# A change to a kernel

A Trainium2 kernel in raw Bass. Each change is traced through the code before it is run; then its result is given, and at the end why.

## The inputs

The reference program's inputs, by name, type and shape:

~~~text
x: float32 [64, 128, 64]
adj: float32 [64, 128, 128]
L0_gnn_W1: float32 [150, 64]
L0_gnn_b1: float32 [64]
L0_gnn_W2: float32 [64, 64]
L0_gnn_b2: float32 [64]
L1_gnn_weight: float32 [4, 1, 64, 64]
L1_gnn_bias: float32 [1, 1, 64]
~~~

## The kernel

This version passes the check below. Parts that the changes do not touch are left out, as marked.

~~~python
import numpy as np
import concourse.bass as bass
from concourse import mybir
from contextlib import ExitStack
B, N, F = 64, 128, 64
W = N + F
NRBF = 150
LOG2 = float(np.log(2.0))
EPS = 1e-5
TILES = N // 2
OCT = 8
OCTETS = TILES // OCT
FIX = 3
KEYS = N - 2 * FIX
CAPS = [56, 38, 32,
        26, 22, 18, 18, 16, 16, 16, 14, 14, 14, 12, 12, 12, 12, 12] + 12 * [10] + 15 * [8] + 14 * [6] + 5 * [4]
assert len(CAPS) == TILES
GROUPS = B // 8
# ... lines 19 to 22 left out
UC = OCT * 128
SETS = [(0, FIX), (FIX, OCT - FIX)] + [(OCT * o, OCT) for o in range(1, OCTETS)]
LEVELS = []
SET_END = []
ITEMS = 0
for n, (first, size) in enumerate(SETS):
    caps = CAPS[first:first + size]
    levels = list(range(caps[0] // 2))
    if n == len(SETS) - 1:
        levels = levels[:1] + levels[:0:-1]
    for lev in levels:
        live = sum(c > 2 * lev for c in caps)
        LEVELS.append((n, lev, live, ITEMS))
        ITEMS += live
    SET_END.append(ITEMS)
UNITS = ITEMS // OCT
assert ITEMS == OCT * UNITS and UNITS % 2 == 0
SIZES = [2, 2, 3, 2, 3, 4, 4, 8, 8, 8]
# ... lines 41 to 49 stand in the diff
    for n, lev, live, at in LEVELS:
        a, b = max(at, lo), min(at + live, hi)
        if a >= b:
            continue
        tile = SETS[n][0] + a - at
        if out and out[-1][2:4] == (b - a, tile) and out[-1][4] + out[-1][1] == lev:
            out[-1] = (out[-1][0], out[-1][1] + 1, *out[-1][2:])
        else:
            out.append((a, 1, b - a, tile, lev))
    return out
TEAMS = [(0, 1, 2), (3, 4), (5, 6), (7,)] + [(t, t + 1) for t in range(8, TILES, 2)]
ROUNDS = []
NEEDED = []
for bk in range(NBLK):
    want = sorted({(2 * lev // 8, tile) for _, n, live, first, lev0 in runs_of_block(bk)
                   for lev in range(lev0, lev0 + n) for tile in range(first, first + live)})
    for k, tile in want:
        team = next(m for m in TEAMS if tile in m)
        for j in range(k + 1):
            if (team, j) not in ROUNDS:
                ROUNDS.append((team, j))
    NEEDED.append(max(ROUNDS.index((next(m for m in TEAMS if tile in m), k)) for k, tile in want) + 1)
    NEEDED[bk] = max(NEEDED[max(0, bk - 1):])
assert all(CAPS[m[0]] <= 8 * sum(r[0] == m for r in ROUNDS) for m in TEAMS)
PASSES = [-(-c // 8) for c in CAPS]
KEY_ROUNDS = -(-KEYS // 8)
KEY_CHUNKS = [(0, 2), (2, 6), (6, 10), (10, KEY_ROUNDS)]
# ... lines 77 to 83 stand in the diff
    for bk, steps in ROUND_STEPS.items():
        if q in steps:
            todo = range(NEEDED[bk - 1], NEEDED[bk])
            n, at = len(steps), q - steps[0]
            out += todo[len(todo) * at // n:len(todo) * (at + 1) // n]
    return out
PARTS = 6
PROWS = UB * 2 * PARTS
ONES = 96
KROWS = ONES + 3
KCH = 3
BROWS = 65
ALWAYS = 63
DMAX = 3.0
ZMAX = 40.0
PMAX = 2.0 ** 60
GBLK = N // (2 * UB)
# ... lines 101 to 108 stand in the diff
DZ_SET = [n + 1 + 2 * (-(-SET_END[n] // OCT) > KEPT_STEP) for n in range(len(SETS))]
ISOLATED = 2.0 ** 20
def runs_of_unit(q):
    out = []
    for n, lev, live, at in LEVELS:
        a, b = max(at, OCT * q), min(at + live, OCT * q + OCT)
        if a < b:
            out.append((a - OCT * q, b - a, SETS[n][0] + a - at, lev == 0))
    return out
WCOLS = [("w1f", F), ("w2bd", 2 * F), ("w1bd", 2 * F), ("b1c", 1), ("b2c", 1), ("kbias", 1), ("zeros", 64),
         ("ident", 128), ("b2row", 2 * F), ("ncap", 128), ("twice", 64)]
GCOLS = [("kbase", KEYS), ("rfix", 2 * FIX), ("rbase", 1), ("gbase", B), ("nodes", N)]
def columns(table):
    at, out = 0, {}
    for name, size in table:
        out[name] = slice(at, at + size)
# ... lines 125 to 128 left out
def build(nc, vx, at, at16, c_w, c_q, c_g, c_l, c_e, out):
# ... lines 130 to 134 left out
    with ctx:
        def sb(name, shape, dt=f32):
            return ctx.enter_context(nc.sbuf_tensor(name, shape, dt))
        def pb(name, shape, dt=f32):
            return ctx.enter_context(nc.psum_tensor(name, shape, dt))
        def sem(name):
            return ctx.enter_context(nc.semaphore(name))
        V = sb("V", [128, TILES, W])
        LT = sb("LT", [128, B, N])
        PR = sb("PR", [128, TILES, 128])
        X = sb("X", [128, B, F])
        SRTF = sb("SRTF", [128, FIX, SLOTMAX])
        SRT = sb("SRT", [128, TILES - FIX, SLOTROW])
        D = sb("D", [128, ITEMS, 2])
        BUF = sb("BUF", [128, 2, OCT, UB * 2 * PARTS], bf16)
# ... lines 150 to 168 left out
        idx = sb("idx", [128, TILES - FIX], i32)
        rid = sb("rid", [128, B])
# ... lines 171 to 182 left out
        phalf = sb("phalf", [128, B])
        lnd = sb("lnd", [128, B])
        degr = sb("degr", [128, TILES])
        sqd = sb("sqd", [128, TILES])
        sqr = sb("sqr", [128, N])
        sq = sb("sq", [128, B])
        pos = sb("pos", [128, B])
        npos = sb("npos", [128, B])
        iso = sb("iso", [128, B])
        deg = sb("deg", [128, B])
        rdeg = sb("rdeg", [128, B])
        dinv = sb("dinv", [128, B])
# ... lines 195 to 198 left out
        onec = sb("onec", [128, 1])
# ... lines 200 to 221 left out
        E = cq[:, 0:UB * 128].bitcast(bf16).rearrange("p (u m) -> p u m", u=UB)
        identb = cq[:, UB * 128:].bitcast(bf16)
        EGb = SRT[:, :, :].rearrange("p t s -> p (t s)")[:, 0:KCH * UB * 64]
        EG = EGb.bitcast(bf16).rearrange("p (c u m) -> p c u m", c=KCH, u=UB)
# ... lines 226 to 235 left out
        e0, t0, h0, tq, phi0, zb = (cols[:, n:n + 1] for n in range(6))
        w1abs = junk[:, 0:128]
# ... lines 238 to 240 left out
        MASK = HALF.bitcast(bf16).rearrange("p (b i) -> p b i", b=B)
        VG = V[:, 0:OCT, 0:N]
        PERM = V[:, :, :].rearrange("p t w -> p (t w)")[:, 0:B * N].rearrange("p (b i) -> p b i", b=B)
        LOGS = PR[:, :, :].rearrange("p t (i b) -> p b t i", i=2)
        Z0 = pb("Z0", [128, UC])
        Z1 = pb("Z1", [128, UC])
        Z2 = pb("Z2", [128, UC])
        PTPf = pb("PTPf", [128, 512])
        PTP = PTPf[:, :].bitcast(bf16)
        PM = pb("PM", [128, 512])
        ROWS2 = Z2[:, 512:512 + 2 * F]
        QF = Z0[:, :].rearrange("p (b a c) -> p b a c", b=GR, a=2)
        QT = Z1[:, 0:512].rearrange("p (b i) -> p b i", b=GR // 2)
        Q3 = Z1[:, 512:1024].rearrange("p (b c) -> p b c", b=GR)
        Q2 = Z2[:, 0:512].rearrange("p (b c) -> p b c", b=GR)
        Q1 = Z2[:, 512:1024].rearrange("p (b c) -> p b c", b=GR)
        QO = PM[:, :].rearrange("p (b c) -> p b c", b=GR)
        names = """s_ptz s_blank s_ones s_mem s_pt0 s_cg s_w s_cst s_wabs s_diag s_setA s_setP s_rowA s_rowP
                   s_mask s_kt s_keyr s_krn s_rk s_sel s_idx s_rt s_xid s_x s_perm s_degr s_sqd s_sqr s_sqt s_sq
                   s_arg s_e s_z1 s_t s_h s_z2 s_y s_p s_run s_mx s_gath s_split s_parts s_ptt s_pt s_deg s_d s_di
# ... lines 261 to 264 left out
                   g_done g_root g_cut g_turn g_back""".split()
        S = {n: sem(n) for n in names}
# ... lines 267 to 269 left out
        block = ctx.enter_context(nc.Block())
        def sorted_slots(tile, tiles, lo, hi):
            if tile < FIX:
                return SRTF[:, tile:tile + tiles, lo:hi]
            return SRT[:, tile - FIX:tile - FIX + tiles, lo:hi]
        def gather(engine, eng, bk):
            engine.wait_ge(S["s_mx"], NEEDED[bk])
            for at, n, live, tile, lev in runs_of_block(bk):
                last = eng.tensor_copy(
                    D[:, at:at + n * live, :].rearrange("p (n t) s -> p n t s", n=n),
                    sorted_slots(tile, live, 2 * lev, 2 * lev + 2 * n).rearrange("p t (n s) -> p n t s", n=n))
            return last
        def block_views(k, units, first):
            shape, items = "p (u r) s -> p u r s", OCT * units
            return (BUF[:, k, :, 0:2 * PARTS * units].rearrange("p r (u a s) -> p a u r s", u=units, a=PARTS),
                    D[:, first:first + items, :].rearrange(shape, u=units),
                    dd[:, 0:items, :].rearrange(shape, u=units), r1[:, 0:items, :].rearrange(shape, u=units),
                    dl[:, 0:items, :].rearrange(shape, u=units))
# ... lines 288 to 299 left out
        @block.sync
        def _(sp):
# ... lines 302 to 307 left out
            for n in range(1, len(SETS)):
                first, size = SETS[n]
                sp.wait_ge(s_row[n], 16 * size)
                sp.dma_start(LT[:, 8 * n - 8:8 * n, :], at[:, 8 * n - 8:8 * n, :]).then_inc(s_adjn[n - 1], 16)
                for a in range(first, first + size):
# ... lines 313 to 318 left out
            with sp.If(general != 0):
                sp.wait_ge(S["s_x"], 16 * (1 + 2 * (TILES - FIX)))
# ... lines 321 to 328 left out
            for n, (g, lo, hi) in enumerate(PIECES):
                sp.wait_ge(S["s_fin"], n + 1)
                graphs = slice(GR * g + lo, GR * g + hi)
                sp.dma_start(out[graphs, :, :].rearrange("b i c -> i b c"), X[:, graphs, :]).then_inc(S["s_out"], 16)
            sp.wait_ge(S["s_out"], len(PIECES) * 16)
        @block.scalar
        def _(act):
# ... lines 336 to 338 left out
            def copy(dst, src):
                return nc.scalar.activation(dst, src, ACT.Copy)
            act.wait_ge(S["s_w"], 16)
            nc.scalar.activation(e0, kbias, ACT.Exp).then_inc(S["s_setA"], 1)
            act.wait_ge(S["s_rowP"], 1)
            act.wait_ge(S["s_mem"], 1)
            copy(b2rows[0:1, :], ROWS2[0:1, :]).then_inc(S["s_rowA"], 1)
            act.wait_ge(S["s_setP"], 1)
            copy(b2p[:, :], Z0[:, 0:1]).then_inc(S["s_setA"], 1)
            act.wait_ge(S["s_setP"], 2)
            nc.scalar.activation(t0, Z1[:, 0:1], ACT.Exp, bias=b1c).then_inc(S["s_setA"], 1)
            act.wait_ge(S["s_setA"], 3)
            nc.scalar.activation(h0, t0, ACT.Ln, bias=1.0).then_inc(S["s_setA"], 1)
            act.wait_ge(S["s_rowP"], 2)
            copy(b2rows[32:33, :], ROWS2[32:33, :]).then_inc(S["s_rowA"], 1)
            act.wait_ge(S["s_setP"], 3)
            nc.scalar.activation(tq, Z1[:, 1:2], ACT.Exp, bias=b2p[:, :]).then_inc(S["s_setA"], 1)
            act.wait_ge(S["s_setA"], 5)
            nc.scalar.activation(phi0, tq, ACT.Ln, bias=1.0).then_inc(S["s_setA"], 1)
# ... lines 358 to 364 stand in the diff
                act.wait_ge(S["s_arg"], q + 1)
                nc.scalar.activation(e[:, k, :], Z0[:, :], ACT.Exp).then_inc(S["s_e"], 1)
            def exp_z1(q, k, first=False):
                act.wait_ge(S["s_z1"], q + 1)
                if not first:
                    act.wait_ge(S["s_h"], q)
                nc.scalar.activation(t[:, :], Z1[:, :], ACT.Exp).then_inc(S["s_t"], 1)
            def ln_z1(q, k):
                act.wait_ge(S["s_t"], q + 1)
                nc.scalar.activation(h[:, k, :], t[:, :], ACT.Ln, bias=1.0).then_inc(S["s_h"], 1)
            def exp_z2(q, k, wait=True):
                act.wait_ge(S["s_z2"], q + 1)
                if wait:
                    act.wait_ge(S["s_p"], q - 1)
                nc.scalar.activation(y[:, k, :], Z2[:, :], ACT.Exp).then_inc(S["s_y"], 1)
            for q in range(4):
                exp_rbf(q, q % 2)
                if q >= 1:
                    exp_z1(q - 1, (q - 1) % 2, first=q == 1)
# ... lines 384 to 395 left out
            with act.Fori(3, UNITS // 2 - 1) as m:
# ... lines 397 to 401 left out
            def logs(n):
                first, size = SETS[n]
                act.wait_ge(S["s_dz"], DZ_SET[n])
                nc.scalar.activation(PR[:, first:first + size, :], PR[:, first:first + size, :], ACT.Ln)\
                    .then_inc(S["s_lnp"], 1)
            for k in range(2):
                q = UNITS - 2 + k
# ... lines 409 to 414 left out
            exp_z1(UNITS - 1, 1)
            exp_z2(UNITS - 3, 1)
            ln_z1(UNITS - 1, 1)
            logs(4)
            exp_z2(UNITS - 2, 0)
            logs(5)
            exp_z2(UNITS - 1, 1)
# ... lines 422 to 425 left out
            with act.If(general != 0):
                with act.Fori(0, OCTETS * GBLK * GSTEPS) as m:
                    for c in range(KCH):
                        act.wait_ge(S["g_arg"], KCH * m + c + 1)
                        nc.scalar.activation(e[:, 0, :], Z0[:, :], ACT.Exp).then_inc(S["g_e"], 1)
# ... lines 431 to 460 left out
            def squares2(n):
                g, lo, hi = PIECES[n]
# ... lines 463 to 465 left out
                nc.scalar.activation(sq2[:, lo:hi, :], xc2[:, lo:hi, :], ACT.Square).then_inc(S["s_sq2"], 1)
# ... lines 467 to 493 left out
        @block.tensor
        def _(pe):
            def mm(o, w, r, start=True, stop=True):
                return nc.tensor.matmul(o, w, r, start=start, stop=stop)
            def keep_awake(n, bank=Z2):
                for _ in range(n):
                    mm(bank[:, 0:512], blank[:, 0:128], blank[:, :])
            def setup_rows(n):
                if n == 0:
                    pe.wait_ge(S["s_mem"], 1)
                    pe.wait_ge(S["s_w"], 16)
                else:
                    pe.wait_ge(S["s_rowA"], n)
                mm(ROWS2, nlw[:, :], w2bd, stop=False)
                last = mm(ROWS2, oner[0:1, :], b2row, start=False, stop=n == 0)
                if n:
                    k = 32 * n - 31
                    last = mm(ROWS2, negb[0:k, :], b2rows[0:k, :], start=False)
                last.then_inc(S["s_rowP"], 1)
            def setup_bias():
                mm(Z0[:, 0:1], w2bd, nl2[:, :], stop=False)
                mm(Z0[:, 0:1], ident, b2c, start=False).then_inc(S["s_setP"], 1)
            def setup_layer1():
                pe.wait_ge(S["s_setA"], 1)
# ... lines 518 to 524 stand in the diff
            def setup_counts():
                pe.wait_ge(S["s_diag"], 1)
                mm(Z1[:, 512:576], ncap, diag[:, :]).then_inc(S["s_setP"], 1)
            def zero_counts(c):
                pe.wait_ge(S["s_mask"], c + 1)
                for b in range(8 * c, 8 * c + 8):
                    last = mm(PM[0:64, 0:128], Zc[:, 63 - b:127 - b], MASK[:, b, :], start=b == 0, stop=b == B - 1)
                if c == 7:
                    last.then_inc(S["s_kt"], 1)
            def select_rows(c):
                first, behind = CHUNK_TILES[c]
                pe.wait_ge(S["s_rk"], c + 1)
                if c:
                    pe.wait_ge(S["s_idx"], c)
                mm(PM[:, 0:behind - first], lower, RW[:, 2 * first:2 * behind:2], stop=False)
                mm(PM[:, 0:behind - first], upper, RW[:, 2 * first + 1:2 * behind:2], start=False)\
                    .then_inc(S["s_sel"], 1)
            def transpose_rows():
                pe.wait_ge(S["s_idx"], len(KEY_CHUNKS))
                nc.tensor.transpose(PM[:, 0:64], RW[:, :], ident[0:64, 0:64]).then_inc(S["s_rt"], 1)
            def transpose_roots():
                pe.wait_ge(S["s_sqr"], 1)
                pe.wait_ge(S["s_pt"], NBLK)
                mm(PTPf[:, 0:64], sqr[:, :], cw[:, WCOL["twice"]]).then_inc(S["s_sqt"], 1)
            def row_degrees(lo, hi):
                pe.wait_ge(S["s_xid"], 1)
                for b in range(lo, hi):
                    if b == lo or b % 8 == 0:
                        pe.wait_ge(s_adjn[b // 8], 16)
                    last = mm(PM[:, b:b + 1], LT[:, b, :], onec[:, :])
                return last
            def args(q, first=False):
                bk = max(n for n in range(NBLK) if STARTS[n] <= q)
                u, k = q - STARTS[bk], bk % 2
                if not first:
                    pe.wait_ge(S["s_e"], q)
                if u == 0:
                    pe.wait_ge(S["s_pt"], bk + 1)
                for c in range(2):
                    last = mm(Z0[:, 512 * c:512 * c + 512], E[0:KROWS, u, :],
                              PT[0:KROWS, k, 512 * c:512 * c + 512])
                last.then_inc(S["s_arg"], 1)
            def quarters(z, lower, upper, m, start=True):
                mm(z[0:64, 0:512], lower, m[0:64, 0:512], start=start)
                mm(z[64:128, 0:512], upper, m[64:128, 0:512], start=start)
                mm(z[64:128, 512:1024], lower, m[0:64, 512:1024], start=start)
                return mm(z[0:64, 512:1024], upper, m[64:128, 512:1024], start=start)
            def layer1(q):
                pe.wait_ge(S["s_e"], q + 1)
                pe.wait_ge(S["s_t"], q)
                quarters(Z1, w1f[0:64, :], w1f[64:128, :], e[:, q % 2, :]).then_inc(S["s_z1"], 1)
            def layer2(q):
                pe.wait_ge(S["s_y"], q)
                for c in range(2):
                    mm(Z2[:, 512 * c:512 * c + 512], b2rows[:, :], ones3[:, :], stop=False)
                pe.wait_ge(S["s_h"], q + 1)
                quarters(Z2, w2bd[0:64, 0:64], w2bd[64:128, 64:128], h[:, q % 2, :], start=False)\
                    .then_inc(S["s_z2"], 1)
            def transpose_block(bk):
                pe.wait_ge(S["s_split"], bk + 1)
                if bk:
                    pe.wait_ge(S["s_pt"], bk)
                rows = 2 * PARTS * SIZES[bk]
                for r in range(OCT):
                    last = nc.tensor.transpose(PTP[0:rows, 128 * r:128 * r + 128], BUF[:, bk % 2, r, 0:rows],
# ... lines 590 to 633 stand in the diff
                if q >= 2:
# ... lines 635 to 650 stand in the diff
            pe.wait_ge(S["s_lnp"], len(SETS))
            pe.wait_ge(S["s_wl2"], 1)
            pe.wait_ge(S["s_fl"], 1)
            general = pe.value_load(flag[0:1, 0:1])
            with pe.If(general != 0):
                pe.wait_ge(S["g_x"], 32)
                with pe.Fori(0, OCTETS * GBLK) as n:
                    pe.wait_ge(S["g_split"], n + 1)
                    for r in range(OCT):
                        last = nc.tensor.transpose(PTP[0:PROWS, 128 * r:128 * r + 128], BUF[:, 0, r, :], identb)
                    last.then_inc(S["g_tr"], 1)
                    pe.wait_ge(S["g_pt"], n + 1)
                    for u in range(GSTEPS):
                        m = GSTEPS * n + u
                        pe.wait_ge(S["g_acc"], m + 1)
                        for c in range(KCH):
                            if c:
                                pe.wait_ge(S["g_e"], KCH * m + c)
                            for a in range(2):
                                last = mm(Z0[:, 512 * a:512 * a + 512], EG[0:KROWS, c, u, :],
                                          PT[0:KROWS, 0, 512 * a:512 * a + 512])
                            last.then_inc(S["g_arg"], 1)
                            pe.wait_ge(S["g_e"], KCH * m + c + 1)
                            for a in range(2):
                                last = mm(Z1[:, 512 * a:512 * a + 512], w1bd0 if c == 0 else w1bdx[:, c - 1, :], e[:, 0, 512 * a:512 * a + 512],
                                          start=c == 0, stop=c == KCH - 1)
                        last.then_inc(S["g_z"], 1)
                        pe.wait_ge(S["g_h"], m + 1)
                        for a in range(2):
                            last = mm(Z2[:, 512 * a:512 * a + 512], w2bd, h[:, 0, 512 * a:512 * a + 512])
                        last.then_inc(S["g_z"], 1)
                for n in range(2 * LTB):
                    pe.wait_ge(S["g_cut"], n + 1)
                    for g in range(4):
                        last = nc.tensor.transpose(PM[:, 128 * g:128 * g + 128], LT[:, 4 * (n // 2) + g, :], ident)
                    last.then_inc(S["g_turn"], 1)
                pe.wait_ge(S["g_back"], 2 * LTB)
                pe.wait_ge(S["g_done"], 1)
            def fold(g):
# ... lines 690 to 693 left out
                for b in range(GR):
                    last = nc.tensor.transpose(QF[:, b, :, :].rearrange("p a c -> p (a c)"), LOGS[:, GR * g + b],
                                               ident)
                last.then_inc(S["s_fold"], 1)
            def term(o, g, w, what, lo=0, hi=GR):
                for b in range(lo, hi, 2):
                    last = mm(o[:, b:b + 2, :], x1t[:, g % 2, b // 2, :], wu[:, w, :], stop=what is None)
                    if what is not None:
                        mm(o[:, b, :], LT[:, GR * g + b, :], what[:, b, :], start=False, stop=False)
                        last = mm(o[:, b + 1, :], LT[:, GR * g + b + 1, :], what[:, b + 1, :], start=False)
                return last
            def transpose_x1(g):
                pe.wait_ge(S["s_x1"], g + 1)
                pe.wait_ge(S["s_perm"], g + 1)
                for b in range(0, GR, 2):
                    mm(QT[0:64, b // 2, :], x1s[:, g % 2, b, :], PERM[:, GR * g + b, :])
                    last = mm(QT[64:128, b // 2, :], x1s[:, g % 2, b + 1, :], PERM[:, GR * g + b + 1, :])
                last.then_inc(S["s_xt"], 1)
# ... lines 712 to 722 left out
            def make_result(n):
                g, lo, hi = PIECES[n]
# ... lines 725 to 729 left out
                term(QO if lo == 0 else Q3, g, 0, b1s, lo, hi).then_inc(S["s_l0"], 1)
            fold(0)
            keep_awake(10)
            fold(1)
            keep_awake(15)
# ... lines 735 to 752 left out
        @block.vector
        def _(dve):
# ... lines 755 to 766 left out
            def sort_round(i):
                team, k = ROUNDS[i]
                live = [a for a in team if CAPS[a] > 8 * k]
                n = max(m for m, (first, _) in enumerate(SETS) if first <= team[0])
                if k == 0:
                    dve.wait_ge(s_row[n], 32 if n == 0 else 16 * SETS[n][1])
                if k:
                    dve.wait_ge(S["s_mx"], ROUNDS.index((team, k - 1)) + 1)
# ... lines 775 to 777 left out
                for a in live:
                    last = V_.max(sorted_slots(a, 1, 8 * k, 8 * k + 8)[:, 0, :], V[:, a, 0:N])
                last.then_inc(S["s_mx"], 1)
            def split(bk):
                link(gather(dve, V_, bk))
                if bk >= 2:
                    dve.wait_ge(S["s_ptt"], bk - 1)
                dve.wait_ge(S["s_split"], bk)
                views = block_views(bk % 2, SIZES[bk], OCT * STARTS[bk])
                first_parts(V_, *views).then_inc(S["s_parts"], 1)
                dve.wait_ge(S["s_parts"], 2 * bk + 1)
                second_parts(V_, *views).then_inc(S["s_parts"], 1)
                dve.wait_ge(S["s_parts"], 2 * bk + 2)
                third_parts(V_, *views).then_inc(S["s_split"], 1)
# ... lines 792 to 797 left out
            def mask(c):
                dve.wait_ge(s_l16[c], 16)
                V_.tensor_scalar(MASK[:, 8 * c:8 * c + 8, :], MASK[:, 8 * c:8 * c + 8, :], 0.0, None, ALU.is_equal)\
                    .then_inc(S["s_mask"], 1)
# ... lines 802 to 807 left out
            def rank(r):
                if r:
                    link(V_.match_replace(KEY[:, :], SK[:, 8 * r - 8:8 * r], KEY[:, :], GONE))
                link(V_.max(SK[:, 8 * r:8 * r + 8], KEY[:, :]))
            def name_rows(c):
                lo, hi = 8 * KEY_CHUNKS[c][0], min(KEYS, 8 * KEY_CHUNKS[c][1])
                link(V_.tensor_scalar(KN[:, lo:hi], SK[:, lo:hi], 1.0 / 128, MAGIC, ALU.mult, ALU.add))
                link(V_.tensor_scalar(KN[:, lo:hi], KN[:, lo:hi], -MAGIC, 128.0, ALU.add, ALU.mult))
                dve.wait_ge(S["s_krn"], 1)
                V_.scalar_tensor_tensor(RW[:, 2 * FIX + lo:2 * FIX + hi], KN[:, lo:hi], rbase, SK[:, lo:hi],
                                        ALU.add, ALU.subtract).then_inc(S["s_rk"], 1)
            def row_indices(c):
                first, behind = CHUNK_TILES[c]
                dve.wait_ge(S["s_sel"], c + 1)
                V_.tensor_copy(idx[:, first - FIX:behind - FIX], PM[:, 0:behind - first]).then_inc(S["s_idx"], 1)
# ... lines 823 to 825 left out
            def permutation(g):
                dve.wait_ge(S["s_xid"], 1)
                dve.wait_ge(S["s_x"], 16 * (1 + 2 * (TILES - FIX)))
# ... lines 829 to 832 left out
            def ranked_roots():
                dve.wait_ge(S["s_mx"], len(ROUNDS))
                first = 0
                while first < TILES:
                    behind = first + 1
                    while first >= FIX and behind < TILES and PASSES[behind] == PASSES[first]:
                        behind += 1
                    last = V_.tensor_reduce(degr[:, first:behind],
                                            sorted_slots(first, behind - first, 0, 8 * PASSES[first]), AX.X, ALU.add)
                    first = behind
                link(last)
                V_.tensor_scalar(degr[:, :], degr[:, :], 1.2e-38, None, ALU.max).then_inc(S["s_degr"], 1)
            def spread_roots():
                dve.wait_ge(S["s_sqd"], 1)
                for i2 in range(2):
                    k = slice(64 * i2, 64 * i2 + 64)
                    last = V_.tensor_copy(sqr[k, i2::2], sqd[k, :])
                last.then_inc(S["s_sqr"], 1)
            def roots_by_graph():
                dve.wait_ge(S["s_sqt"], 1)
                V_.tensor_copy(sq[:, :], PTPf[:, 0:B]).then_inc(S["s_sq"], 1)
            def degrees():
                dve.wait_ge(S["s_deg"], 1)
                V_.tensor_scalar(pos[:, :], PM[:, 0:B], 0.0, None, ALU.is_gt)
                V_.tensor_scalar(npos[:, :], PM[:, 0:B], 0.0, None, ALU.is_le)
                link(V_.tensor_scalar(iso[:, :], PM[:, 0:B], 0.0, None, ALU.is_equal))
                link(V_.tensor_tensor(deg[:, :], PM[:, 0:B], pos[:, :], ALU.mult))
                link(V_.tensor_tensor(deg[:, :], deg[:, :], npos[:, :], ALU.add))
                link(V_.tensor_scalar(deg[:, :], deg[:, :], 1.2e-38, None, ALU.max))
                V_.reciprocal(rdeg[:, :], deg[:, :]).then_inc(S["s_d"], 1)
                dve.wait_ge(S["s_d"], 1)
# ... lines 864 to 894 left out
            def products_check(n):
                first, size = SETS[n]
                after_count()
                V_.tensor_scalar(junk[:, 0:128 * size], PR[:, first:first + size, :].rearrange("p t m -> p (t m)"),
                                 PMAX, 0.0, ALU.is_le, ALU.add, accum_out=okc[:, n:n + 1]).then_inc(S["s_dz"], 1)
            def check_all_but_last():
                dve.wait_ge(S["s_dz"], DZ_ALL - 1)
                dve.wait_ge(S["s_keyr"], 1)
                dve.wait_ge(S["s_setA"], 8)
                link(V_.tensor_reduce(flagc[0:64, 1:2], zsum[:, :], AX.X, ALU.add))
                link(V_.tensor_scalar(flagc[0:64, 1:2], flagc[0:64, 1:2], -1.0, float(N * N), ALU.mult, ALU.add))
                link(V_.tensor_scalar(zsum[:, :], zsum[:, :], float(N), None, ALU.is_ge))
                link(V_.tensor_reduce(zc[0:64, 3:4], zsum[:, :], AX.X, ALU.add))
                link(V_.scalar_tensor_tensor(zc[:, 0:1], b1c, -1.0, b1c, ALU.mult, ALU.max))
                link(V_.tensor_tensor(zc[:, 1:2], zb, zc[:, 0:1], ALU.add))
                link(V_.tensor_reduce(zc[:, 2:3], okc[:, 0:len(SETS) - 1], AX.X, ALU.add))
                link(V_.tensor_tensor(flagc[:, 3:4], flagc[:, 2:3], flagc[:, 1:2], ALU.add))
                link(V_.tensor_tensor(flagc[:, 5:6], flagc[:, 3:4], zc[:, 2:3], ALU.subtract))
                link(V_.scalar_tensor_tensor(flagc[:, 5:6], zc[:, 3:4], ISOLATED, flagc[:, 5:6], ALU.mult, ALU.add))
                link(V_.tensor_scalar(flagc[:, 4:5], flagc[:, 0:1], DMAX, None, ALU.is_le))
                link(V_.scalar_tensor_tensor(flagc[:, 6:7], zc[:, 1:2], ZMAX, flagc[:, 4:5], ALU.is_le, ALU.add))
                link(V_.tensor_tensor(flagc[:, 5:6], flagc[:, 5:6], flagc[:, 6:7], ALU.subtract))
                link(V_.tensor_scalar(flagc[:, 5:6], flagc[:, 5:6],
                                      float(2 + OCTETS * UC - 2 * ITEMS), None, ALU.add))
            for i in range(NEEDED[0]):
                sort_round(i)
# ... lines 921 to 975 stand in the diff
                    spread_roots()
                if q == UNITS - 8:
                    dve.wait_ge(S["s_wl"], 16)
                    monomial_weights()
                if q == UNITS - 7:
                    centred_weights()
                if q == KEPT_STEP:
                    kept_checks()
                if UNITS - 12 <= q < UNITS - 12 + GROUPS:
# ... lines 985 to 990 stand in the diff
                    dst = PR[:, tile:tile + live, :]
                    if runs_done:
                        dve.wait_ge(S["s_run"], runs_done)
                    if fresh:
                        ins = V_.tensor_scalar(dst, src, 1.0, None, ALU.add)
                    else:
                        ins = V_.scalar_tensor_tensor(dst, src, 1.0, dst, ALU.add, ALU.mult)
                    ins.then_inc(S["s_run"], 1)
                    runs_done += 1
                dve.wait_ge(S["s_run"], runs_done)
                V_.sem_inc(S["s_p"], 1)
                for n in range(len(SETS)):
                    if OCT * q < SET_END[n] <= OCT * q + OCT:
                        products_check(n)
            dve.wait_ge(S["s_dz"], DZ_ALL)
            V_.tensor_tensor(flagc[:, 7:8], flagc[:, 5:6], okc[:, len(SETS) - 1:], ALU.subtract)\
                .then_inc(S["s_chk"], 1)
# ... lines 1008 to 1014 stand in the diff
            with dve.If(general != 0):
                dve.wait_ge(S["s_lnp"], len(SETS))
                V_.memset(PR[:, :, :], 0.0).then_inc(S["g_acc"], 1)
                with dve.Fori(0, OCTETS) as o:
                    with dve.Fori(0, GBLK) as c:
                        n = GBLK * o + c
                        dve.wait_ge(S["g_load"], 32 * o + 32)
                        rows = VG.rearrange("p r (c u s) -> p c u r s", c=GBLK, u=UB)
                        V_.tensor_copy(D[:, 0:BI, :].rearrange("p (u r) s -> p u r s", u=UB), rows[:, c])\
                            .then_inc(S["g_d"], 1)
                        dve.wait_ge(S["g_tr"], n + 1)
                        V_.tensor_copy(PT[0:PROWS, 0, :], PTP[0:PROWS, :]).then_inc(S["g_pt"], 1)
                        with dve.Fori(0, GSTEPS) as u:
                            m = GSTEPS * n + u
                            for layer, (z, bias) in enumerate(((Z1, b1c), (Z2, b2p[:, :]))):
                                dve.wait_ge(S["g_z"], 2 * m + layer + 1)
# ... lines 1031 to 1046 left out
                for g in range(GROUPS):
                    last = V_.tensor_copy(PERM[:, GR * g:GR * g + GR, :],
                                          ident.unsqueeze(1).broadcast_to([128, GR, N]))
                last.then_inc(S["s_perm"], 1)
# ... lines 1051 to 1065 left out
            def centre(src, dst, k, lo=0, hi=GR):
                link(V_.tensor_reduce(sm[:, k, lo:hi], src, AX.X, ALU.add))
                return V_.scalar_tensor_tensor(dst, sm[:, k, lo:hi].unsqueeze(2).broadcast_to([128, hi - lo, F]),
                                               -1.0 / F, src, ALU.mult, ALU.add)
            def variance2(n):
                _, lo, hi = PIECES[n]
                dve.wait_ge(S["s_sq2"], n + 1)
                V_.tensor_reduce(vs[:, 1, lo:hi], sq2[:, lo:hi, :], AX.X, ALU.add).then_inc(S["s_vs2"], 1)
            def finish(n):
                g, lo, hi = PIECES[n]
                dve.wait_ge(S["s_rs2"], n + 1)
                V_.tensor_tensor(X[:, GR * g + lo:GR * g + hi, :], xc2[:, lo:hi, :],
                                 rs[:, 1, lo:hi].unsqueeze(2).broadcast_to([128, hi - lo, F]), ALU.mult)\
                    .then_inc(S["s_fin"], 1)
            def start2(n):
                g, lo, hi = PIECES[n]
# ... lines 1082 to 1086 left out
                V_.tensor_tensor(xc2[:, lo:hi, :], (QO if lo == 0 else Q3)[:, lo:hi, :],
                                 dinv[:, GR * g + lo:GR * g + hi].unsqueeze(2).broadcast_to([128, hi - lo, F]), ALU.mult)\
# ... lines 1089 to 1153 left out
        @block.gpsimd
        def _(pool):
# ... lines 1156 to 1158 left out
            G.memset(onec[:, :], 1.0)
# ... lines 1160 to 1176 left out
            def split(bk):
                if bk >= 2:
                    pool.wait_ge(S["s_ptt"], bk - 1)
                pool.wait_ge(S["s_split"], bk)
                views = block_views(bk % 2, SIZES[bk], OCT * STARTS[bk])
                first_parts(G, *views).then_inc(S["s_parts"], 1)
                pool.wait_ge(S["s_parts"], 2 * bk + 1)
                second_parts(G, *views).then_inc(S["s_parts"], 1)
                pool.wait_ge(S["s_parts"], 2 * bk + 2)
                third_parts(G, *views).then_inc(S["s_split"], 1)
            def diagonal():
                pool.wait_ge(S["s_setA"], 6)
                G.tensor_tensor(diag[:, :], ident[0:64, 0:64], phi0[0:64, :].broadcast_to([64, 64]), ALU.mult)\
                    .then_inc(S["s_diag"], 1)
            def gather_rows(first, behind):
                for a in range(first, behind):
                    for c, (lo, hi) in enumerate(CHUNK_TILES):
                        if lo <= a < hi and a in (first, lo):
                            pool.wait_ge(S["s_idx"], c + 1)
                    n = max(m for m, (lo, _) in enumerate(SETS) if lo <= a)
                    G.indirect_dma_start(V[:, a, :], None, vx_r,
                                         bass.IndirectOffsetOnAxis(ap=idx[:, a - FIX:a - FIX + 1], axis=0))\
                        .then_inc(s_row[n], 16)
            def block(bk):
                link(gather(pool, G, bk))
                if bk == NBLK - 1:
                    G.sem_inc(S["s_gath"], 1)
# ... lines 1204 to 1220 stand in the diff
            pool.wait_ge(S["s_fl"], 1)
            general = pool.value_load(flag[0:1, 0:1])
            with pool.If(general != 0):
                with pool.Fori(0, OCTETS * GBLK) as n:
                    pool.wait_ge(S["g_d"], n + 1)
                    views = block_views(0, UB, 0)
                    first_parts(G, *views).then_inc(S["g_parts"], 1)
                    pool.wait_ge(S["g_parts"], 2 * n + 1)
                    second_parts(G, *views).then_inc(S["g_parts"], 1)
                    pool.wait_ge(S["g_parts"], 2 * n + 2)
                    third_parts(G, *views).then_inc(S["g_split"], 1)
                pool.wait_ge(S["s_d"], 1)
                G.tensor_tensor(sq[:, :], deg[:, :], phalf[:, :], ALU.pow).then_inc(S["g_root"], 1)
                for n in range(LTB):
                    c = slice(4 * n, 4 * n + 4)
                    if n:
# ... lines 1237 to 1253 left out
            def add_bias(n):
                _, lo, hi = PIECES[n]
                pool.wait_ge(S["s_xc2"], n + 1)
                G.tensor_tensor(xc2[:, lo:hi, :], xc2[:, lo:hi, :],
                                biasr.unsqueeze(1).broadcast_to([128, hi - lo, F]), ALU.add).then_inc(S["s_xb2"], 1)
            pool.wait_ge(S["s_x"], 16 * (1 + 2 * (TILES - FIX)))
# ... lines 1260 to 1273 left out
def _tables(W1, b1, W2, b2, WL, biasL):
# ... lines 1275 to 1281 left out
    rest = np.broadcast_to((-0.1 * k.astype(np.float64) ** 2)[:, None, None, :], (KCH + 1, UB, 2, 64)).copy()
# ... lines 1283 to 1312 left out
    cg = np.concatenate([np.tile(64 - node[:, 2 * FIX:], (128, 1)), 128 * graph + node[:, 0:2 * FIX], 128 * graph + 64,
                         np.tile(128 * np.arange(B), (128, 1)), np.tile(node, (128, 1))], axis=1).astype(np.float32)
    return cw, c_q, cg, cl, bits[:, 0:KCH].reshape(KROWS, -1)
def kernel(x, adj, L0_gnn_W1, L0_gnn_b1, L0_gnn_W2, L0_gnn_b2, L1_gnn_weight, L1_gnn_bias):
# ... lines 1317 to 1323 left out
    arrays, args = {}, []
    for name, a in (("vx", np.concatenate([adj, x], axis=2)), ("at", turned),
# ... lines 1326 to 1329 left out
        args.append(nc.dram_tensor(f"in_{name}", a.shape, mybir.dt.from_np(a.dtype), kind="ExternalInput").ap())
    out = nc.dram_tensor("out_y", (B, N, F), mybir.dt.float32, kind="ExternalOutput").ap()
    build(nc, *args, out)
    r = run_bass_kernel_spmd(nc, [arrays], core_ids=[0])
    return r.results[0]["out_y"]
~~~

## The check

Each version is built for the chip and then run in the instruction-level simulator with its race detector on. The run must end, and the outputs must be finite and agree with the reference within bounds. A version can fail by a data race, a semaphore race, a deadlock, NaN or inf, wrong values, a read of memory that it has not written, or a refusal by the build. The simulator fills memory that was never written with NaN and refuses most reads of bytes that still belong to an earlier tile.

## Change 1, to the kernel above

~~~diff
--- before.py
+++ after.py
@@ -41,9 +41,16 @@
 STARTS = [sum(SIZES[:n]) for n in range(len(SIZES))]
 NBLK = len(SIZES)
 assert sum(SIZES) == UNITS
-TURN_END = {1: 1, 2: 2}
+TURN_END = {0: 1, 1: 2}
 TURN_BEGIN = {5: 3, 7: 4, 10: 5, 14: 6, 18: 7, 26: 8, 34: 9}
-EVAC_STEP = {1: 2, 3: 3, 5: 4, 8: 5, 12: 6, 16: 7, 24: 8, 32: 9}
+EVAC_STEP = {0: 2, 3: 3, 5: 4, 8: 5, 12: 6, 16: 7, 24: 8, 32: 9}
+SPLIT_STEP = {2: 3, 4: 4}
+ZEROS_FIRST = 5
+RANK_STEP = {1: (2, 6), 4: (6, 8), 5: (8, 10), 7: (10, 13), 8: (13, 16)}
+INDEX_STEP = {1: 1, 6: 2, 9: 3}
+SELECT_STEP = {4: 1, 8: 2, 11: 3}
+TURN_ROWS = 13
+NODE_STEP = 11
 def runs_of_block(bk):
     lo, hi = OCT * STARTS[bk], OCT * (STARTS[bk] + SIZES[bk])
     out = []
@@ -77,7 +84,7 @@
 CHUNK_TILES = [(FIX + 4 * lo, min(TILES, FIX + 4 * hi)) for lo, hi in KEY_CHUNKS]
 GONE = -1e6
 MAGIC = 1.5 * 2.0 ** 23
-ROUND_STEPS = {3: range(1, 2), 4: range(3, 5), 5: range(5, 7), 6: range(7, 11), 7: range(10, 15), 8: range(15, 22),
+ROUND_STEPS = {3: range(2, 3), 4: range(3, 5), 5: range(5, 7), 6: range(7, 11), 7: range(10, 15), 8: range(15, 22),
                9: range(22, 29)}
 def rounds_of_step(q):
     out = []
@@ -101,8 +108,8 @@
 GSTEPS = UB
 LTB = 16
 GR = 8
-DEG0 = 18
-DEGS = UNITS - DEG0
+DEG0 = 14
+DEG1 = UNITS - 1
 PIECES = [(g, 0, GR) for g in range(B // GR - 1)] + [(B // GR - 1, 0, GR // 2), (B // GR - 1, GR // 2, GR)]
 KEPT_STEP = UNITS - 6
 DZ_ALL = 2 + len(SETS)
@@ -358,7 +365,7 @@
             act.wait_ge(S["s_rowP"], 3)
             copy(b2rows[64:65, :], ROWS2[64:65, :]).then_inc(S["s_rowA"], 1)
             act.wait_ge(S["s_setP"], 4)
-            copy(zb, Z0[:, 512:513]).then_inc(S["s_setA"], 1)
+            copy(zb, Z1[:, 2:3]).then_inc(S["s_setA"], 1)
             act.wait_ge(S["s_setP"], 5)
             copy(C1[:, :], Z1[:, 512:576]).then_inc(S["s_setA"], 1)
             def exp_rbf(q, k):
@@ -518,7 +525,7 @@
                 mm(Z1[:, 0:1], w1bd0, e0).then_inc(S["s_setP"], 1)
             def setup_bound():
                 pe.wait_ge(S["s_wabs"], 1)
-                mm(Z0[:, 512:513], w1abs, onec[:, :]).then_inc(S["s_setP"], 1)
+                mm(Z1[:, 2:3], w1abs, onec[:, :]).then_inc(S["s_setP"], 1)
             def setup_layer2():
                 pe.wait_ge(S["s_setA"], 4)
                 mm(Z1[:, 1:2], w2bd, h0).then_inc(S["s_setP"], 1)
@@ -590,44 +597,39 @@
                                                identb)
                 last.then_inc(S["s_ptt"], 1)
             pe.wait_ge(S["s_blank"], 1)
-            keep_awake(9)
+            keep_awake(11)
             setup_rows(0)
             setup_bias()
             setup_layer1()
+            keep_awake(1)
             setup_rows(1)
             setup_layer2()
             pe.wait_ge(S["s_cst"], 16)
             transpose_block(0)
+            keep_awake(1)
             setup_rows(2)
+            pe.wait_ge(S["s_pt0"], 1)
+            pe.wait_ge(S["s_setA"], 2)
+            args(0, first=True)
             setup_bound()
             setup_counts()
-            pe.wait_ge(S["s_pt0"], 1)
-            pe.wait_ge(S["s_setA"], 7)
-            args(0, first=True)
-            zero_counts(0)
-            zero_counts(1)
+            for c in range(ZEROS_FIRST):
+                zero_counts(c)
             for q in range(UNITS):
-                following = [bk for bk, step in TURN_END.items() if step == q]
+                following = [bk for step, bk in TURN_END.items() if step == q]
                 if q in TURN_BEGIN:
                     transpose_block(TURN_BEGIN[q])
                 if q + 1 < UNITS and q + 1 not in (STARTS[bk] for bk in following):
                     args(q + 1)
-                if q == 5:
-                    select_rows(1)
-                if q == 11:
-                    select_rows(2)
-                if q == 15:
-                    select_rows(3)
-                if q == 17:
+                if q in SELECT_STEP:
+                    select_rows(SELECT_STEP[q])
+                if q == TURN_ROWS:
                     transpose_rows()
                 if q == 0:
                     pe.wait_ge(S["s_setA"], 8)
                 layer1(q)
                 if q == 0:
-                    for c in range(2, 5):
-                        zero_counts(c)
-                if q == 1:
-                    for c in range(5, 8):
+                    for c in range(ZEROS_FIRST, 8):
                         zero_counts(c)
                 if q == 2:
                     pe.wait_ge(S["s_rowA"], 3)
@@ -635,16 +637,19 @@
                     layer2(q - 2)
                 for bk in following:
                     transpose_block(bk)
-                    if bk == 1:
-                        select_rows(0)
                     if STARTS[bk] == q + 1:
                         args(q + 1)
-                if q >= DEG0:
-                    row_degrees(q - DEG0, q - DEG0 + 1)
+                if q == 0:
+                    select_rows(0)
+                if DEG0 <= q < DEG1:
+                    lo, hi = ((q + n - DEG0) * B // (DEG1 - DEG0) for n in range(2))
+                    last = row_degrees(lo, hi)
+                    if hi == B:
+                        last.then_inc(S["s_deg"], 1)
+                if q == UNITS - 1:
+                    transpose_roots()
             layer2(UNITS - 2)
             layer2(UNITS - 1)
-            transpose_roots()
-            row_degrees(DEGS, B).then_inc(S["s_deg"], 1)
             pe.wait_ge(S["s_chk"], 1)
             pe.wait_ge(S["s_e"], UNITS)
             mm(Z0[0:1, 0:1], flagc[:, 7:8], onec[:, :]).then_inc(S["s_flp"], 1)
@@ -921,55 +926,44 @@
             split(0)
             dve.wait_ge(S["s_w"], 16)
             V_.scalar_tensor_tensor(w1abs, w1bd0, -1.0, w1bd0, ALU.mult, ALU.max).then_inc(S["s_wabs"], 1)
-            mask(0)
-            mask(1)
+            for c in range(3):
+                mask(c)
             dve.wait_ge(S["s_ptz"], 1)
             evac_block(0)
             V_.sem_inc(S["s_pt0"], 1)
+            for c in range(3, 8):
+                mask(c)
             for i in range(NEEDED[0], NEEDED[1]):
                 sort_round(i)
-            for c in range(2, 8):
-                mask(c)
             make_keys()
             rank(0)
             rank(1)
             name_rows(0)
+            row_indices(0)
             evac_block(1)
-            row_indices(0)
             for i in range(NEEDED[1], NEEDED[2]):
                 sort_round(i)
-            split(2)
             runs_done = 0
             for q in range(UNITS):
-                if q == 2:
-                    for r in range(2, 6):
-                        rank(r)
-                    name_rows(1)
-                if q == 3:
-                    row_indices(1)
-                if q == 5:
-                    split(4)
-                if 7 <= q < 9:
-                    rank(2 * q - 8)
-                    rank(2 * q - 7)
-                if q == 8:
-                    name_rows(2)
-                if q == 9:
-                    row_indices(2)
-                if 10 <= q < 13:
-                    rank(2 * q - 10)
-                    rank(2 * q - 9)
-                if q == 12:
-                    name_rows(3)
-                if q == 13:
-                    row_indices(3)
-                if q == 15:
+                if q in INDEX_STEP and INDEX_STEP[q] == 2:
+                    pass
+                for r in range(*RANK_STEP.get(q, (0, 0))):
+                    rank(r)
+                    c = [hi for lo, hi in KEY_CHUNKS].index(r + 1) if any(hi == r + 1 for lo, hi in KEY_CHUNKS) else 0
+                    if c:
+                        name_rows(c)
+                if q - 1 in INDEX_STEP:
+                    row_indices(INDEX_STEP[q - 1])
+                if q == NODE_STEP:
                     node_indices()
+                if q == NODE_STEP:
                     link(V_.tensor_scalar(C1[:, :], C1[:, :], 1.0 - N * LOG2, None, ALU.add))
                 if q in EVAC_STEP:
                     evac_block(EVAC_STEP[q])
                 for i in rounds_of_step(q):
                     sort_round(i)
+                if q in SPLIT_STEP:
+                    split(SPLIT_STEP[q])
                 if q == UNITS - 13:
                     ranked_roots()
                 if q == UNITS - 3:
@@ -985,6 +979,7 @@
                     permutation(q - UNITS + 12)
                 if q == UNITS - 1:
                     check_all_but_last()
+                    degrees()
                 dve.wait_ge(S["s_y"], q + 1)
                 for r, live, tile, fresh in runs_of_unit(q):
                     src = y[:, q % 2, 128 * r:128 * (r + live)].rearrange("p (t m) -> p t m", m=128)
@@ -1008,7 +1003,6 @@
             dve.wait_ge(S["s_flp"], 1)
             V_.tensor_copy(flag[:, :], Z0[0:1, 0:1]).then_inc(S["s_fl"], 1)
             roots_by_graph()
-            degrees()
             dve.wait_ge(S["s_sq"], 1)
             dve.wait_ge(S["s_fl"], 1)
             general = dve.value_load(flag[0:1, 0:1])
@@ -1204,17 +1198,16 @@
                 split(bk)
             diagonal()
             block(1)
-            gather_rows(3, 11)
-            block(3)
-            gather_rows(11, 21)
+            block(2)
+            gather_rows(3, 14)
+            gather_rows(14, 24)
             block(5)
-            gather_rows(21, 27)
+            gather_rows(24, 30)
             block(6)
-            gather_rows(27, 39)
+            gather_rows(30, 42)
             block(7)
-            gather_rows(39, 60)
+            gather_rows(42, TILES)
             block(8)
-            gather_rows(60, TILES)
             block(9)
             pool.wait_ge(S["s_degr"], 1)
             G.tensor_tensor(sqd[:, :], degr[:, :], phalf[:, :], ALU.pow).then_inc(S["s_sqd"], 1)
~~~

### Trace

1. The diff, in order.
- Schedule tables: TURN_END becomes step→block {0:1, 1:2}. EVAC_STEP moves block 2 to step 0. SPLIT_STEP, RANK_STEP, INDEX_STEP, SELECT_STEP, TURN_ROWS=13 and NODE_STEP=11 are new. ROUND_STEPS[3] becomes step 2.
- DEG0=14 and DEG1=43 (UNITS=44) respread `row_degrees` (PM, LT).
- ScalarE `copy(zb, ...)` and TensorE `setup_bound` move from Z0[:,512:513] to Z1[:,2:3].
- TensorE: two extra `keep_awake(1)` (Z2[:,0:512]); `args(0)` moves ahead of bound and counts, with s_setA>=2; zero_counts 0–4 early and 5–7 at q=0; select_rows(0) at q=0; transpose_roots at q=43.
- VectorE: masks 0–2 before evac 0, the rest after; row_indices(0) before evac 1; splits 0, 3, 4; degrees() at q=43.
- Pool: blocks 1, 2, 5–9, with gather_rows regrouped.

2. Setup, Z0. `setup_bias` writes Z0[:,0:1] and ScalarE reads it into b2p with s_setA=2. Can `args(0)` overwrite it early? `pe.wait_ge(S["s_setA"], 2)` closes that. The old zb column has left Z0, so s_setA=7 is no longer needed there.

3. Setup, Z1. s_setP counts bias 1, layer1 2, layer2 3, bound 4, counts 5. s_setA counts e0, b2p, t0, h0, tq, phi0, zb, C1 = 8. `setup_bound` now writes Z1 bank 0, where `tq` reads Z1[:,1:2] after s_setP 3. Is that read finished? TensorE has seen s_rowA 2 (issued after h0, before tq), s_setA 2, s_pt0 and s_wabs. None of the printed waits implies s_setA 5. The bytes differ, but the bank and quadrants are shared, and the Trainium skill's PSUM page says a TensorE write and a ScalarE read at one moment in one bank and quadrant collide. Between them TensorE runs transpose_block(0), setup_rows(2) and args(0), and waits for VectorE's transfer of block 0. The tiny tq read is ready straight after layer2's matmul. Overlap in time is thus improbable, but no printed semaphore excludes it; the producer of s_ptz is left out.

4. Does the start flag in Z1 bank 0 spoil a sum? The three column results are each complete in one matmul, and bits, not data, are cleared. Harmless. `layer1(0)` overwrites Z1 only after s_setA 8, which covers the zb and C1 reads. The added `keep_awake(1)` hits Z2 bank 0, while ROWS2 is Z2[:,512:640], bank 1.

5. First trip. STARTS = 0,2,4,7,9,12,16,20,28,36. TensorE q=0: args(1), s_setA 8, layer1(0), zero_counts 5–7, transpose_block(1), select_rows(0). The transpose needs s_split 2 from Pool, whose gather needs s_mx NEEDED[1]; VectorE does those rounds before make_keys. Select needs s_rk 1, which VectorE raises in name_rows(0) after its wait for s_krn. The producer of s_krn is left out. Formerly it had to come before exp_rbf(2), because args(2) followed select_rows(0); the work available then, args(1) and layer1(0), is still issued first. Only layer1(1) is now behind the select, and its consumer exp_z1(1) follows exp_rbf(2) on ScalarE. No cycle appears.

6. VectorE row_indices(0) waits s_sel 1 and then evac 1 gives s_pt 2. TensorE needs s_pt 2 only in args(2), at q=1, after the select. TensorE zero_counts(3) and (4) need masks issued after evac 0, which does not need those matmuls. This closes too.

7. Block 2. Items 32–55 all lie in set 0 (63 items), so NEEDED[2] asks only for tiles 0–2, and Pool's `block(2)` before `gather_rows(3, 14)` cannot wait on its own gathers. TensorE transposes block 2 at q=1, needing s_split 3 and s_pt 2. VectorE at q=0 waits for s_ptt 3; TensorE gets there without s_p. args(4), at q=3, finds s_pt 3. PT slot 0 is reused after args(1), which precedes that transpose on TensorE.

8. Block 3, items 56–71, needs tiles 3–7. VectorE at q=2 takes row_indices(1), which waits s_sel 2 from TensorE q=4. TensorE there needs args(5), s_e 5 and layer2(1), s_y 1; exp_z2(0) needs nothing of s_p. VectorE has then raised s_p to 2. Next `sort_round` waits s_row[1]=80; tiles 3–7 are issued after idx 1, before the idx 2 wait at tile 11. Then split(3) sees s_mx, s_split 3, s_ptt>=2. split(4) at q=4 follows rounds of steps 3 and 4. The s_parts and s_split increments alternate engines, but each split waits s_split>=bk, so they are ordered, as are dd, r1, dl.

9. Middle trips. Rank ends: r+1=6 at q=1, 10 at q=5, 16 at q=8, giving name_rows 1, 2, 3. Row indices fall at VectorE q=2, 7, 10, against selects at TensorE q=4, 8, 11. At q=8 args(9) needs s_pt 5, done at VectorE step 5; at q=11 args(12) needs s_pt 6, done at step 8. transpose_rows at q=13 against node_indices at q=11 has two steps of lead, as the y double buffer permits (exp_z2 needs s_p q−1). The dead `pass` branch does nothing.

10. Gathers. Chunks are tiles 3–10, 11–26, 27–42, 43–63. Block 7 (items 160–223) needs tiles up to 31; Pool issues 24–41 before it. Block 8 (224–287) reaches tiles 40–47, of which 42–47 are issued by `gather_rows(42, TILES)` before block 8. The ranges 3–14–24–30–42–64 leave no gap or repeat, so every s_row total is met.

11. Degrees. Steps 14–42 give 29 slices: q=14 does b 0–1, q=17 does 6–7, q=18 does 8–10 with an s_adjn[1] wait, q=42 does 61–63 and raises s_deg. s_xid guards PM against node_indices. s_adjn[7] is needed about q=39, long after its gathers. VectorE degrees() at q=43 waits s_deg, already issued at q=42. Formerly `s_sq` was awaited only after `degrees()`.

12. transpose_roots at q=43 waits s_sqr, raised by VectorE at q=41, and s_pt 10, raised at step 32. PTPf is free then. Its reader waits s_sqt. This stands.

13. Weighing: values, counts and buffers agree, and no cycle is seen. The riskiest new access is `mm(Z1[:, 2:3], w1abs, ...)` beside tq's read of Z1[:,1:2]. Its bytes are disjoint, and the s_pt0 wait keeps it late in time rather than by a proven order. The forecast is a pass, with a bank conflict as the main alternative.

Verdict before the run: it passes the check (chance of passing: 66 in 100).

### Result

The version failed with a data race.

~~~text
PsumBankConflict: PSUM bank conflict (core 0): PE WRITE(Z1) and the earlier Activation READ(Z1) both use PSUM bank 2, partitions 0-31, and nothing orders them: the earlier instruction is Activation instruction #9 and engine PE is only synchronized with Activation instructions through #8.
Prior Instruction I-274 : ACT Activation wait:S[s_setP]>=3 out=[dt.float32@cols_set+3:[[8, 128], [1, 1]]] in=[dt.float32@Z1_set+1:[[1024, 128], [1, 1]], dt.float32@b2p_set:[[1, 128], [1, 1]], 1, 0] func=ActivationFunctionType.Exp  update:S[s_setA]++1
Current Instruction I-669 :  PE Matmult wait:S[s_wabs]>=1 out=[dt.float32@Z1_set+2:[[1024, 128], [1, 1]]] in=[dt.float32@onec_set:[[1, 128], [1, 1]], dt.float32@junk_set:[[1024, 128], [1, 128]]] start_tensor_calc=True stop_tensor_calc=True tile_size=(128, 128) tile_position=(0, 0)  update:S[s_setP]++1
~~~

## Trying a fix

Step 3 found this fault: Activation #9 is the `tq` read of Z1[:,1:2] after `s_setP` 3, and PE, synchronized through #8, writes Z1[:,2:3] in bank 2. A repair must supply `s_setA` 5, counted by that read, before `setup_bound` writes.

~~~diff
--- before.py
+++ after.py
@@ -526,4 +526,5 @@
             def setup_bound():
                 pe.wait_ge(S["s_wabs"], 1)
+                pe.wait_ge(S["s_setA"], 5)
                 mm(Z1[:, 2:3], w1abs, onec[:, :]).then_inc(S["s_setP"], 1)
             def setup_layer2():
~~~

The fifth increment of `s_setA` belongs to the `tq` activation, so its read ends before TensorE writes the bound column. That activation needs only `setup_layer2`, `setup_rows(1)` and the bias, all issued earlier, so the wait closes no cycle. `setup_counts` writes the other bank of Z1, and `layer1(0)` keeps its wait for 8. The remaining risk is a later fault in the respread schedule, especially around left-out waits. Chance of passing: 77 in 100.

The patched version passed the check.

The pass confirms that the wait orders the bound's matmul after the `tq` read and that no cycle or second fault shows; the patched version was not run on a chip. The patch cures the fault and gives up only that matmul's freedom to start before `tq` ends. "A repair must supply `s_setA` 5" is too strong: a column in a bank and quadrants with no pending access by another engine would also do.

## Why change 1 failed

The rule that decides is in the Trainium skill's PSUM page: engines are kept apart by bank and quadrant, not by address. Before the change no wait protected the matmul either; its target `Z0[:, 512:513]` lay in Z0's second bank, away from `tq`.

On a chip an actual overlap would raise PSUM_COLLISION and could corrupt the read. Other work lies between the two, so overlap is perhaps rare (not run), but nothing excludes it.

The trace in hindsight. Step 3 found the exact pair and saw that no printed semaphore orders it, yet weighed it by timing: "Overlap in time is thus improbable". Step 13 repeated this as "the s_pt0 wait keeps it late in time rather than by a proven order" and forecast a pass. Step 6 is wrong on a side point: `transpose_block(2)` waits for `s_pt` 2 as well as `args(2)`, as step 7 says; it too follows `select_rows(0)`, so no cycle arises.

The assumption was that likely timing can stand in for an order. The race detector needs a chain of waits, and `s_pt0` comes from VectorE after `evac_block(0)`, a path that no printed wait ties to `tq`. The absent chain should have made a failure by data race the forecast.

To carry over. When a change moves a small PSUM result to another bank, list the other engines' pending accesses to that bank and quadrant and find the semaphore value that covers each one. Disjoint columns or a long gap in time do not replace that wait.
